# A change to a kernel

A Trainium2 kernel in raw Bass. Each change is traced through the code before it is run; then its result is given, and at the end why.

## The inputs

The reference program's inputs, by name, type and shape:

~~~text
L0_attn_a_x: float32 [8, 512, 256]
L0_attn_a_Wq: float32 [256, 256]
L0_attn_a_Wk: float32 [256, 256]
L0_attn_a_Wv: float32 [256, 256]
L0_attn_a_Wo: float32 [256, 256]
L0_attn_a_Wbeta: float32 [16, 256]
L0_attn_a_rms_weight: float32 [256]
L0_attn_b_wq: float32 [256, 256]
L0_attn_b_bq: float32 [256]
L0_attn_b_wk: float32 [256, 256]
L0_attn_b_bk: float32 [256]
L0_attn_b_wv: float32 [256, 256]
L0_attn_b_bv: float32 [256]
L0_attn_b_wo: float32 [256, 256]
L0_attn_b_bo: float32 [256]
L0_ffn_W_exp: float32 [256, 1024]
L0_ffn_b_exp: float32 [1024]
L0_ffn_up_weights: float32 [10, 512, 2, 2]
L0_ffn_up_bias: float32 [1024]
L0_ffn_down_weights: float32 [10, 512, 2, 2]
L0_ffn_W_con: float32 [1024, 256]
L0_ffn_b_con: float32 [256]
L0_ffn_down_bias: float32 [256]
L1_attn_a_log_dt: float32 [256]
L1_attn_a_log_A_real: float32 [256, 32]
L1_attn_a_A_imag: float32 [256, 32]
L1_attn_a_C_real: float32 [256, 32]
L1_attn_a_C_imag: float32 [256, 32]
L1_attn_a_W: float32 [256, 256]
L1_attn_a_b: float32 [256]
L1_attn_b_W_in: float32 [256, 1288]
L1_attn_b_conv_w: float32 [768, 4]
L1_attn_b_conv_b: float32 [768]
L1_attn_b_dt_bias: float32 [8]
L1_attn_b_A_log: float32 [8]
L1_attn_b_norm_w: float32 [512]
L1_attn_b_W_out: float32 [512, 256]
L1_ffn_weight: float32 [256, 256]
L1_ffn_gate_w: float32 [8, 256]
L1_ffn_lora_U: float32 [8, 16, 256]
L1_ffn_lora_V: float32 [8, 256, 16]
~~~

## The kernel

This version passes the check below. Parts that the changes do not touch are left out, as marked.

~~~python
from contextlib import ExitStack
import concourse.bass as bass
from concourse import mybir
ALU = mybir.AluOpType
ACT = mybir.ActivationFunctionType
F32 = mybir.dt.float32
F32R = mybir.dt.float32r
AX = mybir.AxisListType
P = 128
B, S, D = 8, 512, 256
TPB = S // P
NT = B * TPB
KD = D // P
# ... lines 14 to 16 left out
class Core:
    def __init__(self, nc, ctx):
        self.nc, self.ctx, self.sems = nc, ctx, []
        sb = self.sbuf
        self.X = sb("X", [P, NT, D])
        self.bn = sb("bn", [P, NT, 6])
        self.mv = sb("mv", [P, NT, 2])
        self.rstd = sb("rstd", [P, NT])
        self.shift = sb("shift", [P, NT])
# ... lines 26 to 35 left out
    def sbuf(self, name, shape, ctx=None):
        return (ctx or self.ctx).enter_context(self.nc.sbuf_tensor(name, shape, F32))
    def halves(self, name, shape, ctx=None):
        return (ctx or self.ctx).enter_context(self.nc.sbuf_tensor(name, shape, F32R))
    def psum(self, name, shape, ctx=None):
        return (ctx or self.ctx).enter_context(self.nc.psum_tensor(name, shape, F32))
    def sem(self, name, ctx=None):
        handle = self.nc.alloc_semaphore(name)
        self.sems.append(handle)
        return handle
# ... lines 46 to 54 left out
        self.core = core
# ... lines 56 to 59 left out
        core = self.core
# ... lines 61 to 63 left out
        core = self.core
# ... lines 65 to 74 left out
def row_scales(nc, core, tag, aggregated=False, load=None):
# ... lines 76 to 88 left out
class Butterfly:
    def __init__(self, nc, core, sources):
        self.sources = sources
        self.offset = nc.sbuf_base
# ... lines 93 to 96 left out
        self.loaded = core.sem("bf_loaded")
# ... lines 98 to 102 left out
        self.up_d = nc.dram_tensor("bf_up_dram", [P, KD, HID], F32).ap()
        self.down_d = nc.dram_tensor("bf_down_dram", [P, HID // P, D], F32).ap()
# ... lines 105 to 108 left out
    def bring_back(self, sp, n):
        to, src = ((self.up, self.up_d), (self.down, self.down_d))[n]
# ... lines 111 to 124 left out
    def run(self, nc, pool):
# ... lines 126 to 135 left out
        for n in range(2 * NSTAGE):
            up = n < NSTAGE
            rows = [self.up[:, 0, :], self.up[:, 1, :], self.up_b[:, 0, :]] if up else [
# ... lines 139 to 158 left out
def ffn_prepare(nc, core, bf, up_bias, b_con, down_bias):
    with ExitStack() as ctx:
# ... lines 161 to 163 left out
        loaded = core.sem("fp_loaded")
# ... lines 165 to 169 left out
        NH = HID // P
        @block.sync
        def _(sp):
            sp.dma_start(bf.bias_h[:], up_bias).then_inc(ub_in, 16)
# ... lines 174 to 201 left out
class FeedForward:
    NH = HID // P
    RING = 4
    TWICE = 8
    def __init__(self, nc, core, bf, tag, tile, h_lo, psT, psH, psY, back=()):
        self.nc, self.core, self.bf, self.back = nc, core, bf, back
        self.shared = len(psT) == 1
        self.psT, self.psH, self.psY = psT + psY[1:] if self.shared else psT, psH, psY
        NH = self.NH
# ... lines 211 to 213 left out
        self.xn = tile("xn", [P, TPB, D], F32)
# ... lines 215 to 219 left out
        sem = lambda n: core.sem(f"{tag}_{n}")
        self.xn_done, self.xb_done, self.tr_done = sem("xn_done"), sem("xb_done"), sem("tr_done")
# ... lines 222 to 228 left out
    def tensor(self, pe, between):
        nc, psT, psH, psY, NH = self.nc, self.psT, self.psH, self.psY, self.NH
        def turn(b):
            for k in range(KD):
# ... lines 233 to 236 left out
                for j in range(TPB):
                    if k == 0:
                        pe.wait_ge(self.xn_done, TPB * b + j + 1)
# ... lines 240 to 242 left out
        def expand(b, m):
            if NH * b + m >= 2:
                pe.wait_ge(self.h_done, NH * b + m - 1)
            cols = slice(m * P, (m + 1) * P)
# ... lines 247 to 252 left out
        def contract(b, j):
# ... lines 254 to 257 left out
            rows = slice(j * P, (j + 1) * P)
# ... lines 259 to 279 left out
    def scalar(self, act, between):
        nc, core, psT, psH, NH = self.nc, self.core, self.psT, self.psH, self.NH
        def normalize(b, j):
            if b and j == 0:
                act.wait_ge(self.tr_done, KD * b)
            t = TPB * b + j
            nc.scalar.activation(self.xn[:, j, :], core.X[:, t, :], ACT.Identity, bias=core.shift[:, t:t + 1],
                                 scale=core.rstd[:, t:t + 1]).then_inc(self.xn_done, 1)
        def take_turned(b):
            for k in range(KD):
# ... lines 290 to 292 left out
                nc.scalar.activation(self.x_hi[:, k, :], psT[k], ACT.Identity).then_inc(self.x_hi_done, 1)
# ... lines 294 to 296 left out
        for b in range(B):
            for m in range(NH):
# ... lines 299 to 302 left out
                gelu = lambda out: nc.scalar.activation(out, psH[m % 2], ACT.Gelu, bias=self.bf.bias_h[:, m:m + 1])
# ... lines 304 to 307 left out
                gelu(self.h[:, n % self.RING, :]).then_inc(self.h_done, 1)
# ... lines 309 to 313 left out
    def vector(self, dve, between, after_rows=lambda b, j: None):
        nc, core, bf, psT, psY, NH = self.nc, self.core, self.bf, self.psT, self.psY, self.NH
        tt = nc.vector.tensor_tensor
        def split_up(k):
            nc.vector.tensor_copy(self.up_hi[:, k, :], bf.up[:, k, :]).then_inc(self.up_hi_done, 1)
            dve.wait_ge(self.up_hi_done, k + 1)
            tt(self.up_lo[:, k, :], bf.up[:, k, :], self.up_hi[:, k, :], ALU.subtract).then_inc(self.up_done, 1)
        def split_down(n):
            half = slice(n * NH // 2, (n + 1) * NH // 2)
            nc.vector.tensor_copy(self.down[:, half, 0, :], bf.down[:, half, :]).then_inc(self.down_hi_done, 1)
            dve.wait_ge(self.down_hi_done, n + 1)
            tt(self.down[:, half, 1, :], bf.down[:, half, :], self.down[:, half, 0, :],
               ALU.subtract).then_inc(self.down_done, 1)
        def rest_of_turned(b):
            for k in range(KD):
                dve.wait_ge(self.x_hi_done, KD * b + k + 1)
                tt(self.x_lo[:, k, :], psT[k], self.x_hi[:, k, :], ALU.subtract).then_inc(self.x_lo_done, 1)
        def parts_of_hidden(b, m):
# ... lines 332 to 336 left out
            tt(self.h_lo[:, m, :], self.h[:, n % self.RING, :], self.h_hi[:, m, :],
               ALU.subtract).then_inc(self.h_lo_done, 1)
        def add_rows(b, j):
            t = TPB * b + j
            dve.wait_ge(self.xn_done, t + 1)
            tt(core.X[:, t, :], core.X[:, t, :], bf.bias_y[:], ALU.add).then_inc(self.xb_done, 1)
            dve.wait_ge(self.y_ps, t + 1)
            dve.wait_ge(self.xb_done, t + 1)
            tt(core.X[:, t, :], psY[j % 2][:, 0:D], core.X[:, t, :], ALU.add).then_inc(self.x_done, 1)
            dve.wait_ge(self.x_done, t + 1)
            nc.vector.bn_stats(core.bn[:, t, :], core.X[:, t, :]).then_inc(self.bn_done, 1)
        for loaded in self.back[0:1]:
# ... lines 349 to 352 left out
        for loaded in self.back[1:2]:
# ... lines 354 to 401 left out
        self.loaded = core.sem("mx_loaded")
# ... lines 403 to 408 left out
def mixture_stage(nc, core, mx, tag, beside=None, out=None):
    with ExitStack() as ctx:
        ER = E_LORA * R_LORA
        G = E_LORA
        xn = core.sbuf(f"{tag}_xn", [P, TPB, D], ctx)
# ... lines 414 to 422 left out
        sem = lambda n: core.sem(f"{tag}_{n}", ctx)
        xn_done, tr_done, xnT_done, tg_ps, b_ps, max_done, shifted, exp_done = (
            sem("xn_done"), sem("tr_done"), sem("xnT_done"), sem("tg_ps"), sem("b_ps"), sem("max_done"),
# ... lines 426 to 435 left out
        if out is not None:
            @block.sync
            def _(sp):
                to = out.rearrange("b (t p) d -> p (b t) d", p=P)
                for n in range(2 * B):
                    sp.wait_ge(x_done, n + 1)
                    sp.dma_start(to[:, 2 * n:2 * n + 2, :], core.X[:, 2 * n:2 * n + 2, :]).then_inc(stored, 16)
                sp.wait_ge(stored, 16 * 2 * B)
        @block.scalar
        def _(act):
            def normalize(b):
                if b:
                    act.wait_ge(tr_done, KD * b)
                for j in range(TPB):
                    t = TPB * b + j
                    nc.scalar.activation(xn[:, j, :], core.X[:, t, :], ACT.Identity, bias=core.shift[:, t:t + 1],
                                         scale=core.rstd[:, t:t + 1]).then_inc(xn_done, 1)
            def copy_turned(b):
                for k in range(KD):
# ... lines 455 to 457 left out
                    nc.scalar.activation(xnT[:, b % 2, k, :], psT[k][:], ACT.Identity).then_inc(xnT_done, 1)
# ... lines 459 to 461 left out
            for b in range(B):
# ... lines 463 to 471 left out
                nc.scalar.activation(tgT[:], psT[0][:], ACT.Identity).then_inc(tgT_done, 1)
        @block.tensor
        def _(pe):
            def turn(b):
                for k in range(KD):
# ... lines 477 to 480 left out
                    for j in range(TPB):
                        if k == 0:
                            pe.wait_ge(xn_done, TPB * b + j + 1)
# ... lines 484 to 530 left out
        def _(dve):
            def add_rows(b, h):
                t = TPB * b + 2 * h
                dve.wait_ge(y_ps, 2 * b + h + 1)
                dve.wait_ge(xn_done, TPB * (b + 1))
                nc.vector.tensor_tensor(core.X[:, t:t + 2, :], psB[:, b % 2, h], core.X[:, t:t + 2, :],
                                        ALU.add).then_inc(x_done, 1)
            def statistics(b):
                if out is not None:
                    return
                for j in range(TPB):
                    dve.wait_ge(x_done, 2 * b + j // 2 + 1)
                    nc.vector.bn_stats(core.bn[:, TPB * b + j, :], core.X[:, TPB * b + j, :]).then_inc(bn_done, 1)
# ... lines 544 to 547 left out
            for b in range(B):
                dve.wait_ge(tg_ps, b + 1)
                nc.vector.tensor_reduce(gmax[:], pair[:, :, :, ER:], AX.X, ALU.max).then_inc(max_done, 1)
# ... lines 551 to 553 left out
                nc.vector.tensor_tensor(gate[:], pair[:, :, :, ER:], spread(gmax[:], [P, 2, 2, G], 3),
                                        ALU.subtract).then_inc(shifted, 1)
# ... lines 556 to 558 left out
                nc.vector.tensor_reduce(gsum[:], gate4, AX.X, ALU.add).then_inc(sum_done, 1)
# ... lines 560 to 579 left out
CPT = P // NMODE
NMT = D // CPT
NJ = 32
NI = S // NJ
NF = S // P
HB = S // 2
NFT = HB // P
ROUND = 1.5 * 2.0 ** 23
PI = 3.141592653589793
class LongConv:
    def __init__(self, nc, core, ctx, sources):
        self.sources = sources
        self.fwd = core.sbuf("lc_fwd", [P, TPB, S], ctx)
        self.fwd_in, self.loaded = core.sem("lc_fwd_in"), core.sem("lc_loaded")
    def allocate_spectrum(self, core, ctx):
        right = lambda n, s: ctx.enter_context(core.nc.sbuf_tensor(n, s, F32, side="right"))
        self.k = right("lc_k", [P, 2, NFT, 4, D])
# ... lines 597 to 602 stand in the diff
        _, inv, w_t, b = self.sources
        sp.dma_start(self.inv[:], inv.rearrange("(k p) n -> p k n", p=P)).then_inc(self.loaded, 16)
        sp.dma_start(self.w[:], w_t.rearrange("(k p) n -> p k n", p=P)).then_inc(self.loaded, 16)
        sp.dma_start(self.b[:], b.unsqueeze(0).broadcast_to([P, D])).then_inc(self.loaded, 16)
class ConvTaps:
    DT, AR, DR, DI, MAG, SIN, COS, TURN, RN, FR, ABS, T0, T1, NRE, NIM, DEN = range(16)
    LDT, LAR, AIM, CRE, CIM = range(5)
    EXPS, DECAYS, ROOTS, POWERS, TAPS = 2, 5, 11, 14, 22
    RATES, MAGS, PHASES, TURNS, SPREAD, READY = 7, 9, 12, 17, 48, 52
    def __init__(self, nc, core, ctx, lc, sources):
        self.lc, self.sources = lc, sources
        self.par = core.sbuf("ck_par", [P, 5, NMT], ctx)
# ... lines 615 to 626 left out
        self.loaded = core.sem("ck_loaded")
# ... lines 628 to 635 left out
    def tensor(self, nc, pe, b, m):
# ... lines 637 to 642 left out
        for t in range(m * per, (m + 1) * per):
            strip = slice(t % TPB * NJ, (t % TPB + 1) * NJ)
# ... lines 645 to 649 left out
    def move_taps(self, nc, act):
        act.wait_ge(self.k_ps, 1)
        to = self.kT.rearrange("p k (u q c) -> p q u k c", q=TPB, c=CPT)
        taps = self.psK[:].rearrange("p u (r k c) -> p r u k c", r=TPB, c=CPT)
        for q in range(TPB):
            for r in range(TPB):
                nc.scalar.activation(to[r * NJ:(r + 1) * NJ, q], taps[q * NJ:(q + 1) * NJ, r],
                                     ACT.Identity).then_inc(self.kT_done, 1)
    def load(self, sp):
# ... lines 659 to 662 left out
        self.lc.load_forward(sp)
    def spread_taps(self, nc, act, q):
        f = (self.f_re, self.f_im)[q]
        to = self.fm[:, q].rearrange("p t (i c) -> p t i c", c=CPT)
        for c in range(CPT):
            nc.scalar.activation(to[:, :, :, c], f[:], ACT.Identity, scale=self.chan[:, c:c + 1]).then_inc(self.act_n, 1)
    def scalar(self, nc, act, b):
# ... lines 670 to 681 left out
        if b == 2:
            act.wait_ge(self.vec, self.PHASES)
            a(v[:, self.SIN, :], v[:, self.FR, :], ACT.Sin, scale=2 * PI).then_inc(self.act_n, 1)
            a(v[:, self.ABS, :], v[:, self.FR, :], ACT.Abs).then_inc(self.act_n, 1)
            a(f[:, 2, :], f[:, 0, :], ACT.Sin, scale=2 * PI).then_inc(self.act_n, 1)
            a(f[:, 3, :], f[:, 0, :], ACT.Abs).then_inc(self.act_n, 1)
            act.wait_ge(self.act_n, self.ROOTS - 2)
            a(v[:, self.COS, :], v[:, self.ABS, :], ACT.Sin, scale=-2 * PI,
              bias=self.half_pi[:]).then_inc(self.act_n, 1)
            a(f[:, 3, :], f[:, 3, :], ACT.Sin, scale=-2 * PI, bias=self.half_pi[:]).then_inc(self.act_n, 1)
        if b == 3:
# ... lines 693 to 695 left out
            a(g_im[:], g_im[:], ACT.Sin, scale=2 * PI).then_inc(self.act_n, 1)
            a(g_re[:], g_re[:], ACT.Sin, scale=-2 * PI, bias=self.half_pi[:]).then_inc(self.act_n, 1)
# ... lines 698 to 703 left out
    def vector(self, nc, dve, b, j):
# ... lines 705 to 753 left out
        if b == 2 and j > 2:
            step(tt(g_im[:, half(j - 3)], g_im[:, half(j - 3)], g_re[:, half(j - 3)], ALU.subtract))
# ... lines 756 to 780 left out
        if at == (4, 2):
            step(tt(self.f_re[:], f3[0], f3[1], ALU.subtract))
# ... lines 783 to 786 left out
        if at == (5, 0):
            step(stt(self.f_im[:], f3[0], -1.0, f3[1], ALU.mult, ALU.subtract))
# ... lines 789 to 795 left out
def conv_spectra(nc, core, lc, ck, scales_tag):
    with ExitStack() as ctx:
        kT = ck.kT
        psF = core.psum("cs_psF", [P, 2, 512], ctx)
        f_ps = core.sem("cs_f_ps", ctx)
        f_out = core.sem("cs_f_out", ctx)
        scales = RowScales(core, scales_tag, ctx)
        block = ctx.enter_context(nc.Block())
        @block.sync
        def _(sp):
            lc.load(sp)
        @block.tensor
        def _(pe):
            pe.wait_ge(lc.fwd_in, 16)
            pe.wait_ge(ck.kT_done, TPB * TPB)
            for m in range(2 * NF):
                if m >= 2:
                    pe.wait_ge(f_out, m - 1)
                h = m // NF
                taps = range(TPB) if h else range(TPB // 2)
                for k in taps:
                    row = k if h else k + TPB // 2
                    last = nc.tensor.matmul(psF[:, m % 2, 0:D], lc.fwd[:, row, (m % NF) * P:(m % NF + 1) * P],
                                            kT[:, k, :], start=(k == 0), stop=(k == taps[-1]))
                last.then_inc(f_ps, 1)
# ... lines 821 to 826 stand in the diff
            for m in range(2 * NF):
                h, c, ft = m // NF, m % NF // NFT, m % NFT
                k = lc.k[:, h, ft]
                src = psF[:, m % 2, 0:D]
                dve.wait_ge(f_ps, m + 1)
                if c == 0:
                    nc.vector.tensor_copy(k[:, 0, :], src)
                    nc.vector.tensor_copy(k[:, 3, :], src).then_inc(f_out, 1)
# ... lines 835 to 848 stand in the diff
        sem = lambda n: core.sem(f"{tag}_{n}", ctx)
# ... lines 850 to 891 stand in the diff
                if i == 0 and u == 0:
                    pe.wait_ge(lc.loaded, 48)
                pe.wait_ge(y_done, 8 * (i + 1))
                pe.wait_ge(g_done, max(4 * i + u - 1, 0))
                for blk in range(2):
                    for n, (c, ft) in enumerate((c, ft) for c in range(2) for ft in range(NFT)):
                        last = nc.tensor.matmul(psY[:, u % 2, blk * HB:(blk + 1) * HB],
                                                y[:, i % 2, blk, ft, c, b * D + dk * P:b * D + (dk + 1) * P],
# ... lines 900 to 911 stand in the diff
                    if i < PAIRS:
                        transform(i, s)
                    if i:
                        inverse(i - 1, s)
                    if i and s == 2:
                        project(i - 1, 0)
                    if i > 1 and s == 0:
                        project(i - 2, 1)
            project(PAIRS - 1, 1)
        @block.gpsimd
        def _(pool):
            def add(out, a, b):
                return nc.gpsimd.tensor_tensor(out, a, b, ALU.add)
            for i in range(PAIRS):
                for s, (ft, blk) in enumerate(steps):
                    halves = lambda q: prod[:, s % 2, q].rearrange("p r c b d -> p r c (b d)")
                    pool.wait_ge(prod_done, 4 * i + s + 1)
                    if i >= 2 and s == 0:
                        pool.wait_ge(c_ps, 4 * (i - 1))
                    if blk == 0:
                        add(y[:, i % 2, 0, ft], halves(0)[:, :, 0], halves(0)[:, :, 1]).then_inc(y_done, 2)
                        add(y[:, i % 2, 1, ft], halves(1)[:, :, 0], halves(1)[:, :, 1]).then_inc(part_done, 1)
                    else:
                        add(part[:], halves(0)[:, :, 0], halves(0)[:, :, 1]).then_inc(part_done, 1)
                        pool.wait_ge(part_done, 2 * (2 * i + ft + 1))
                        add(y[:, i % 2, 1, ft], y[:, i % 2, 1, ft], part[:]).then_inc(y_done, 2)
                for b in range(2):
                    for t in tiles(i, b):
                        if t == 2 * i * TPB:
                            pool.wait_ge(xn_done, 8 * (i + 1))
                            pool.wait_ge(lc.loaded, 48)
                        add(core.X[:, t, :], core.X[:, t, :], lc.b[:]).then_inc(xb_done, 1)
        @block.vector
        def _(dve):
            def products(i, s):
                ft, blk = steps[s]
                dve.wait_ge(f_ps, 4 * i + s + 1)
# ... lines 949 to 952 left out
                for q in range(2 - blk):
                    for r in range(2):
                        last = nc.vector.tensor_tensor(
                            prod[:, s % 2, q, r], psF[:, s % 2].rearrange("p c (b d) -> p c b d", b=2),
                            lc.k[:, q, ft, 2 * r:2 * r + 2, :].unsqueeze(2).broadcast_to([P, 2, 2, D]), ALU.mult)
                last.then_inc(prod_done, 1)
            def update(i, b):
                dve.wait_ge(o_ps, 2 * i + b + 1)
                for j, t in enumerate(tiles(i, b)):
                    dve.wait_ge(xb_done, t + 1)
                    nc.vector.tensor_tensor(core.X[:, t, :], psO[:, j // 2, j % 2, :], core.X[:, t, :],
                                            ALU.add).then_inc(x_done, 1)
                for t in tiles(i, b):
                    dve.wait_ge(x_done, t + 1)
                    nc.vector.bn_stats(core.bn[:, t, :], core.X[:, t, :]).then_inc(bn_done, 1)
# ... lines 968 to 977 stand in the diff
                        update(i - 2, 1)
            update(PAIRS - 1, 1)
def conv_constants():
    import numpy as np
    l = np.arange(-HB, HB)[:, None]
    f = np.arange(HB)[None, :]
    turn = np.pi * (((2 * f + 1) * l) % (2 * S)) / S
    fwd = np.concatenate([np.cos(turn), -np.sin(turn)], 1)
    inv = fwd[HB:].T / HB
    index = np.concatenate([np.arange(NJ), NJ * np.arange(NI).reshape(TPB, NI // TPB).T.reshape(-1)])
    chan = np.arange(P)[:, None] // NMODE == np.arange(CPT)[None, :]
    return [np.ascontiguousarray(a.astype(np.float32)) for a in (fwd, inv, index, chan)]
NH = 16
HD = D // NH
PAD = 32
HPT = P // PAD
NG_H = NH // HPT
# ... lines 995 to 1000 left out
def distance_attention_stage(nc, core, bf, tag, wq, wk, bq, bk, wv, bv, wo, bo, sel):
    with ExitStack() as ctx:
        sbf = lambda n, s: core.sbuf(f"{tag}_{n}", s, ctx)
        sb16 = lambda n, s: ctx.enter_context(nc.sbuf_tensor(f"{tag}_{n}", s, BF16))
        parts_d = nc.dram_tensor(f"{tag}_parts_dram", [B * 2 * KD * 3, P, S], BF16).ap()
        lens_d = nc.dram_tensor(f"{tag}_lens_dram", [B, 3, 2 * NH, S], BF16).ap()
# ... lines 1007 to 1013 left out
        sq = bf.up[:].rearrange("p k (a s) -> p (k a) s", s=S)
        xn = bf.up[:, 0, :].rearrange("p (j d) -> p j d", d=D)
        oT = bf.down[:].rearrange("p (g two) d -> p g (two d)", two=2)
        xnT = sbf("xnT", [P, KD, S])
        raw = sbf("raw", [P, S])
        rest = sbf("rest", [P, S])
        parts = sb16("parts", [P, 2, 3, S])
        lens = sb16("lens", [P, 3, S])
        stack = sb16("stack", [P, 2, 2, HPT, S])
        va = sbf("va", [P, 2, TPB, NH * VW + PAD - VW])
        at_dist = nc.sbuf_base
        dist = sbf("dist", [P, 2, HPT, TPB, S])
        mq = sbf("mq", [P, 2, HPT, TPB])
        at_weights = nc.sbuf_base
        pT = sbf("pT", [P, HPT, 2, 2, S])
# ... lines 1029 to 1033 left out
        psO = core.psum(f"{tag}_psO", [P, 512], ctx)
        free = dist[:, 1].rearrange("p i q s -> p (i q s)")
        sq0 = free[:, 0:2 * KD * S].rearrange("p (k s) -> p k s", s=S)
        xn0 = free[:, 2 * KD * S:2 * KD * S + TPB * D].rearrange("p (j d) -> p j d", d=D)
        word, half = 4, HPT * TPB * S * 4
        at_rows = at_dist + half + (2 * KD * S + TPB * D) * word
        places = {"up_hi": at_weights, "up_lo": at_weights + KD * HID * word, "down": at_weights + 2 * KD * HID * word,
                  "h_hi": at_dist, "h_lo": at_dist + half // 2, "xn": at_rows, "x_hi": at_rows + TPB * D * word,
                  "x_lo": at_rows + (TPB * D + KD * S) * word, "h": at_rows + (TPB * D + 2 * KD * S) * word}
        tile = lambda n, shape, dtype: nc.alloc_sbuf_tensor_at(f"f1_{n}", shape, dtype, offset=places[n])
        ffn = FeedForward(nc, core, bf, "f1", tile, places["h_lo"], [psO[:]], [psT[:, 0, n, :] for n in range(2)],
                          [psT[:, 1, n, :] for n in range(2)])
        sem = lambda n: core.sem(f"{tag}_{n}", ctx)
        loaded, va_set, nbq_done = sem("loaded"), sem("va_set"), sem("nbq_done")
        ring_in, ring_out = sem("ring_in"), sem("ring_out")
        xn_done, sq_done, first_done, rest_done, second_done, split_done = (
            sem("xn_done"), sem("sq_done"), sem("first_done"), sem("rest_done"), sem("second_done"), sem("split_done"))
# ... lines 1051 to 1121 left out
        def _(sp):
# ... lines 1123 to 1133 left out
            def store(b, p):
                sp.wait_ge(split_done, at(b, NPR, p + 1))
                core.behind(sp)
                sp.dma_start(parts_d[bass.ds(at(b, NPR * 3, p * 3), 3)].rearrange("k p s -> p k s"),
                             parts[:, p % 2]).then_inc(parts_out[p % 2], 16)
# ... lines 1139 to 1193 left out
        def _(pe):
# ... lines 1195 to 1198 left out
            def score(b, own, g, i, q):
                to, gg = fill(b, ("s", g, i, q)), g % NG_H
# ... lines 1201 to 1228 left out
            def turn_rows(b, own, k):
                to = fill(b, ("trx", k))
                if k == 0:
                    pe.wait_ge(xn_done, at(own, TPB, TPB))
                for j in range(TPB):
                    rows = (xn0 if b is None else xn)[:, j, k * P:(k + 1) * P]
                    last = turn(to[:, j * P:(j + 1) * P], rows, core.ident[:])
                last.then_inc(ring_in, 1)
            def project(b, p):
                to = fill(b, ("pj", p))
# ... lines 1239 to 1243 left out
            def lengths(b, own):
                to = fill(b, ("len",))
# ... lines 1246 to 1250 left out
            def project_v(b, j):
                to = fill(b, ("v", j))
# ... lines 1253 to 1256 left out
            def out_turn(b, own, j):
                to = fill(b, ("ot", j))
# ... lines 1259 to 1263 left out
            def out_turn_back(b, j):
                to = fill(b, ("tb", j))
# ... lines 1266 to 1269 left out
            def out_project(b, j):
                to = fill(b, ("y", j))
# ... lines 1272 to 1405 left out
        def _(act):
            a = nc.scalar.activation
            def normalise(b):
                core.apart(act)
                for j in range(TPB):
                    t = at(b, TPB, j)
                    a((xn0 if b[0] is None and b[1] == 0 else xn)[:, j, :], core.X[:, t, :], ACT.Identity, bias=core.shift[:, bass.ds(t, 1)],
                      scale=core.rstd[:, bass.ds(t, 1)]).then_inc(xn_done, 1)
# ... lines 1414 to 1506 left out
        def _(dve):
            tt, copy, ts = nc.vector.tensor_tensor, nc.vector.tensor_copy, nc.vector.tensor_scalar
            def scale(first, end, n):
# ... lines 1510 to 1528 left out
            def take_projection(b, own, p):
# ... lines 1530 to 1532 left out
                scale, bias = (-2.0, nbq[:, p:p + 1]) if p < KD else (1.0, bqk[:, 1, p - KD:p - KD + 1])
# ... lines 1534 to 1696 left out
        self.loaded = core.sem("sw_loaded")
# ... lines 1698 to 1706 left out
def state_space_stage(nc, core, tag, sw):
    with ExitStack() as ctx:
# ... lines 1709 to 1711 left out
        xn = sbf("xn", [P, TPB, D])
# ... lines 1713 to 1734 left out
        psY = core.psum(f"{tag}_psY", [P, 512], ctx)
        psO = core.psum(f"{tag}_psO", [P, 512], ctx)
        sem = lambda n: core.sem(f"{tag}_{n}", ctx)
        loaded, cleared, scaled = sw.loaded, sem("cleared"), sem("scaled")
        a_exp = sem("a_exp")
        xn_done, tr_done, xnT_done = sem("xn_done"), sem("tr_done"), sem("xnT_done")
        p_ps, p_done, tap, conv_done, silu_done = sem("p_ps"), sem("p_done"), sem("tap"), sem("conv_done"), sem("silu_done")
        dt_ps, dt_step, dt_act, cs_ps = sem("dt_ps"), sem("dt_step"), sem("dt_act"), sem("cs_ps")
        x_ps, g_ps, c_ps = sem("x_ps"), sem("g_ps"), sem("c_ps")
        xdt_done, xdec_done, g_done, l_done, lexp_done, m_done = (
# ... lines 1745 to 1749 left out
        yT_ps, yT_done, o_ps, x_done = sem("yT_ps"), sem("yT_done"), sem("o_ps"), sem("x_done")
# ... lines 1751 to 1897 left out
        def _(act):
            a = nc.scalar.activation
            def normalise(b):
                if b:
                    act.wait_ge(tr_done, b * KD)
                for j in range(TPB):
                    t = b * TPB + j
                    a(xn[:, j, :], core.X[:, t, :], ACT.Identity, bias=core.shift[:, t:t + 1],
                      scale=core.rstd[:, t:t + 1]).then_inc(xn_done, 1)
# ... lines 1907 to 1945 left out
            def back(b, u, more):
# ... lines 1947 to 1951 left out
                def decays(n):
# ... lines 1953 to 1955 left out
                    for h in range(HM):
                        last = a(lt[:, n % 2, h, :], psC[:, h // 4, (h % 4) * P:(h % 4 + 1) * P], ACT.Relu,
                                 bias=dv[:, CS, n, h:h + 1], scale=-1.0)
# ... lines 1959 to 2147 left out
CT = 16
# ... lines 2149 to 2151 left out
def delta_inputs(nc, core, tag, x, ident, w_qk, w_vb, feat, tok_nbk, beside, cleared):
    with ExitStack() as ctx:
# ... lines 2154 to 2157 left out
        xn = sbf("xn", [P, 4, D])
# ... lines 2159 to 2164 left out
        parts = [sbf(f"part{n}", [P, 2, 4, P // CT, 4, CT]) for n in range(4)]
# ... lines 2166 to 2169 left out
        sem = lambda n: core.sem(f"{tag}_{n}", ctx)
        qk_in, vb_in = sem("qk_in"), sem("vb_in")
        xn_done, tr_done, xnT_done = sem("xn_done"), sem("tr_done"), sem("xnT_done")
# ... lines 2173 to 2196 left out
        def _(sp):
# ... lines 2198 to 2206 left out
            rows = tok_nbk.rearrange("(j p) g i f -> j p i g f", p=P)
# ... lines 2208 to 2488 left out
def delta_scan(nc, core, tag, kx, feat, tok_nbk, wo, rms_w, masks, beside):
    with ExitStack() as ctx:
        sbf = lambda n, s: core.sbuf(f"{tag}_{n}", s, ctx)
        G, Q, H = 4, 32, 2
# ... lines 2493 to 2529 left out
        psO = psDO[0][:, 256:512].rearrange("p (j g t) -> p j g t", j=G, g=G)
        psM = [ps(f"psM{h}", [P, 2, G, G // H, Q])[:, 0] for h in range(H)]
        al = ps("al", [P, 512])
        psY = ps("psY", [P, 512])
        sem = lambda n: core.sem(f"{tag}_{n}", ctx)
        masks_in, loaded, wo_done, eps_set, cleared, zeroed = (
            sem("masks_in"), sem("loaded"), sem("wo_done"), sem("eps_set"), sem("cleared"), sem("zeroed"))
# ... lines 2537 to 2539 left out
        x_ps, q_ps, b_ps, w_ps, o1_ps, e_ps, m_ps, o_ps, y_ps = (
            sem("x_ps"), sem("q_ps"), sem("b_ps"), sem("w_ps"), sem("o1_ps"), sem("e_ps"), sem("m_ps"),
            sem("o_ps"), sem("y_ps"))
# ... lines 2543 to 2558 left out
        def _(sp):
# ... lines 2560 to 2567 left out
            def load_kx(c):
                for h in range(2 * G):
                    rows = slice(h * HD, (h + 1) * HD)
                    sp.dma_start(flat(kx[rows, h]), k_d[c][rows].rearrange("p j n -> p (j n)")).then_inc(kx_in, 16)
# ... lines 2572 to 2586 left out
            def turn(ch, more):
# ... lines 2588 to 2597 left out
                ch.wait(sp, o_ps, 1, 0)
# ... lines 2599 to 2624 left out
        def _(pe):
# ... lines 2626 to 2640 left out
            def within(ch):
# ... lines 2642 to 2646 left out
                last.then_inc(o_ps, 1)
# ... lines 2648 to 2742 left out
        def _(act):
# ... lines 2744 to 2754 left out
            def keys(ch):
# ... lines 2756 to 2758 left out
                a(split(wg[:, :, 1, :]), ng[ch.n // 2 % 2][:, :, ch.u], ACT.Identity).then_inc(wn_done, 1)
                ch.wait(act, q_ps, 1, 0)
                for e in range(2):
                    a(split(nbm[:, :, e, :]), ng[ch.n // 2 % 2][:, :, ch.u], ACT.Identity, scale=par[:, e:e + 1]).then_inc(nbm_done, 1)
            def take_out(ch):
                pos = ch.cc * CT
                ch.wait(act, o_ps, 1, 1)
                a(oTb[:, ch.j % 2, :, pos:pos + CT], psO.rearrange("p j g t -> p (j g) t"),
                  ACT.Identity).then_inc(oe_done, 1)
            def tile_ready(y, u, back):
# ... lines 2769 to 2771 left out
                a(oT[:, u], src, ACT.Identity).then_inc(oT_done, 1)
                a(osq[:, u], src, ACT.Square).then_inc(osq_done, 1)
            def root(y, u):
                y.wait(act, y_ps, 1, 1)
                a(r[:, u:u + 1], (psY, al)[u][:, D:D + 1], ACT.Sqrt, scale=1.0 / D, bias=eps6[:]).then_inc(root_done, 1)
            def turn(ch, more):
                ch.wait(act, wt_done, 1, 1)
                ch.wait(act, w_ps, 1, 0)
                for e in range(2):
                    a(wtm[:, :, e, :], wg[:, :, 0, :], ACT.Identity, scale=par[:, e:e + 1]).then_inc(wtm_done, 1)
# ... lines 2782 to 2784 left out
                a(window(pb, 7, [[8, 6], [48, 13]]), window(bg, 3 * Q + 2, [[1, 6], [Q, 13]]),
                  ACT.Identity).then_inc(pb_done, 1)
                a(window(pb, 14 * 48 + 15, [[16, 8], [128, 7]]), window(bg, 9 * Q + 8, [[1, 8], [Q, 7]]),
                  ACT.Identity).then_inc(pb_done, 1)
# ... lines 2789 to 2821 left out
        def _(dve):
# ... lines 2823 to 2833 left out
            def solve(ch):
# ... lines 2835 to 2837 left out
                for p in range(CT // 2):
                    s, lo = 2 * p, 2 * p + 1
# ... lines 2840 to 2845 left out
                    else:
# ... lines 2847 to 2855 left out
                        red(window(al, at(lo, s), [[AL + 1, nx], [AL, nt]]),
                            window(pb, first - s, [[row + col, nx], [row, nt], [1, s + 1]]), AX.X, ALU.add).then_inc(sol, 1)
                        n += 1
                    if nx == 2:
                        step(n)
                        own_col = window(al, at(lo + 1, lo), [[AL, nt - 1], [1, 1]])
                        stt(own_col, window(bg, CT + s + (lo + 1) * Q, [[Q, nt - 1], [1, 1]]),
                            window(al, at(lo, s), [[1, 1]]), own_col, ALU.mult, ALU.add).then_inc(sol, 1)
# ... lines 2864 to 2883 left out
            def turn(ch, more):
# ... lines 2885 to 2891 left out
                if ch.n:
                    ch.wait(dve, x_ps, 1, 1)
                    tt(residual, vT[:, :, ch.u], psX, ALU.subtract).then_inc(wt_done, 1)
# ... lines 2895 to 2914 left out
                ch.wait(dve, o_ps, 1, 0)
# ... lines 2916 to 2940 left out
def hybrid_layers_program(nc, x, ident, w_qk, w_vb, d_wo, rms_w, par, before, own,
                          w_exp, b_exp, w_con_t, up_w, down_w, up_bias, b_con, down_bias,
                          wq, wk, bq, bk, wv, bv, a_wo, bo, sel,
                          fwd, inv, conv_wt, conv_bias, modes, index, chan,
                          weight_t, gate_t, u_t, v,
                          w_in, conv_w, conv_b, dt_bias, a_log, norm_w, w_out, upto, out):
    with ExitStack() as ctx:
        core = Core(nc, ctx)
        tok_nbk = nc.dram_tensor("tok_nbk", [S, 4, 4, P], F32).ap()
        feat = [nc.dram_tensor(f"feat_{n}", [S // CT // 2, P, 4, P], F32).ap() for n in ("k", "q", "nbk", "v")]
        with ExitStack() as ffn_ctx:
            core.ctx = ffn_ctx
            bf = Butterfly(nc, core, [w_exp, b_exp, w_con_t, up_w, down_w])
            core.ctx = ctx
            with ExitStack() as delta_ctx:
                bf.allocate_folding(core, delta_ctx)
                kx = core.sbuf("ds_kx", [P, 8, 4, 2, 4, CT], delta_ctx)
                delta_inputs(nc, core, "di", x, ident, w_qk, w_vb, feat, tok_nbk, bf, kx)
                delta_scan(nc, core, "ds", kx, feat, tok_nbk, d_wo, rms_w, (par, before, own), bf)
                ffn_prepare(nc, core, bf, up_bias, b_con, down_bias)
            row_scales(nc, core, "r1")
            distance_attention_stage(nc, core, bf, "a1", wq, wk, bq, bk, wv, bv, a_wo, bo,
                                     sel)
            row_scales(nc, core, "r3", True)
            core.clear_semaphores()
            lc = LongConv(nc, core, ffn_ctx, (fwd, inv, conv_wt, conv_bias))
            with ExitStack() as taps_ctx:
                ck = ConvTaps(nc, core, taps_ctx, lc, (modes, index, chan))
# ... lines 2969 to 2975 stand in the diff
        sw = StateSpaceWeights(core, w_in, conv_w, conv_b, dt_bias, a_log, norm_w, w_out, upto)
        mixture_stage(nc, core, mx, "m1", sw)
        row_scales(nc, core, "r6", True)
        state_space_stage(nc, core, "s1", sw)
        row_scales(nc, core, "r7")
        mixture_stage(nc, core, mx, "m2", out=out)
def kernel(**inputs):
    import numpy as np
    import concourse.bacc as _bacc
    from concourse import mybir as _mybir
    from concourse.bass_utils import run_bass_kernel_spmd as _run
# ... lines 2987 to 2991 left out
    par, before, own = delta_constants()
    fwd, inv, index, chan = conv_constants()
    sel = attention_constants()
    laid = dict(
# ... lines 2996 to 3002 left out
        sel=sel, fwd=fwd, inv=inv, conv_wt=c("W").T, conv_bias=c("b"),
# ... lines 3004 to 3023 left out
~~~

## The check

Each version is built for the chip and then run in the instruction-level simulator with its race detector on. The run must end, and the outputs must be finite and agree with the reference within bounds. A version can fail by a data race, a semaphore race, a deadlock, NaN or inf, wrong values, a read of memory that it has not written, or a refusal by the build. The simulator fills memory that was never written with NaN and refuses most reads of bytes that still belong to an earlier tile.

## Change 1, to the kernel above

~~~diff
--- before.py
+++ after.py
@@ -597,6 +597,22 @@
         self.inv = right("lc_inv", [P, NF, HB])
         self.w = right("lc_w", [P, KD, D])
         self.b = right("lc_b", [P, D])
+        parts = lambda n, s: ctx.enter_context(core.nc.sbuf_tensor(n, s, F32R, side="right"))
+        self.fwd_hi, self.fwd_lo = parts("lc_fwd_hi", [P, TPB // 2, S]), parts("lc_fwd_lo", [P, TPB // 2, S])
+        self.w_hi, self.w_lo = parts("lc_w_hi", [P, KD, D]), parts("lc_w_lo", [P, KD, D])
+        self.fwd_hi_done, self.fwd_done = core.sem("lc_fwd_hi_done"), core.sem("lc_fwd_done")
+        self.w_hi_done, self.w_done = core.sem("lc_w_hi_done"), core.sem("lc_w_done")
+    def high_parts(self, nc, act):
+        act.wait_ge(self.fwd_in, 16)
+        nc.scalar.activation(self.fwd_hi[:], self.fwd[:, TPB // 2:, :], ACT.Identity).then_inc(self.fwd_hi_done, 1)
+        act.wait_ge(self.loaded, 48)
+        nc.scalar.activation(self.w_hi[:], self.w[:], ACT.Identity).then_inc(self.w_hi_done, 1)
+    def low_parts(self, nc, dve):
+        dve.wait_ge(self.fwd_hi_done, 1)
+        nc.vector.tensor_tensor(self.fwd_lo[:], self.fwd[:, TPB // 2:, :], self.fwd_hi[:],
+                                ALU.subtract).then_inc(self.fwd_done, 1)
+        dve.wait_ge(self.w_hi_done, 1)
+        nc.vector.tensor_tensor(self.w_lo[:], self.w[:], self.w_hi[:], ALU.subtract).then_inc(self.w_done, 1)
     def load_forward(self, sp):
         sp.dma_start(self.fwd[:], self.sources[0].rearrange("(k p) n -> p k n", p=P)).then_inc(self.fwd_in, 16)
     def load(self, sp):
@@ -821,6 +837,7 @@
         @block.scalar
         def _(act):
             scales.scalar(nc, act)
+            lc.high_parts(nc, act)
         @block.vector
         def _(dve):
             scales.vector(nc, dve, aggregated=True)
@@ -835,14 +852,20 @@
                 else:
                     nc.vector.tensor_scalar(k[:, 1, :], src, -1.0, None, ALU.mult)
                     nc.vector.tensor_copy(k[:, 2, :], src).then_inc(f_out, 1)
-def conv_stage(nc, core, lc, tag):
+                if m == NF:
+                    lc.low_parts(nc, dve)
+def conv_stage(nc, core, lc, bf, tag):
     with ExitStack() as ctx:
         PAIRS = B // 2
-        xn = core.sbuf(f"{tag}_xn", [P, 2, TPB, 2, D], ctx)
+        xn = core.sbuf(f"{tag}_xn", [P, 2, 2, D], ctx)
+        xn_hi = core.halves(f"{tag}_xn_hi", [P, 2, TPB, 2, D], ctx)
+        xn_lo = core.halves(f"{tag}_xn_lo", [P, 2, TPB, 2, D], ctx)
         prod = core.sbuf(f"{tag}_prod", [P, 2, 2, 2, 2, 2, D], ctx)
         part = core.sbuf(f"{tag}_part", [P, 2, 2 * D], ctx)
         y = core.sbuf(f"{tag}_y", [P, 2, 2, NFT, 2, 2 * D], ctx)
-        g = core.sbuf(f"{tag}_g", [P, 2, 2, KD, S], ctx)
+        g = core.sbuf(f"{tag}_g", [P, 2, S], ctx)
+        g_hi = nc.alloc_sbuf_tensor_at(f"{tag}_g_hi", [P, 2, KD, S], F32R, offset=bf.offset)
+        g_lo = nc.alloc_sbuf_tensor_at(f"{tag}_g_lo", [P, 2, KD, S], F32R, offset=bf.offset + 2 * KD * S * 4)
         psF = core.psum(f"{tag}_psF", [P, 2, 2, 512], ctx)
         psY = core.psum(f"{tag}_psY", [P, 2, 512], ctx)
         psO = core.psum(f"{tag}_psO", [P, 2, 2, D], ctx)
@@ -850,42 +873,57 @@
         xn_done, f_ps, prod_done, part_done, y_done, c_ps, g_done, o_ps, xb_done, x_done, bn_done = (
             sem("xn_done"), sem("f_ps"), sem("prod_done"), sem("part_done"), sem("y_done"), sem("c_ps"),
             sem("g_done"), sem("o_ps"), sem("xb_done"), sem("x_done"), sem("bn_done"))
+        xn_lo_done, g_lo_done = sem("xn_lo_done"), sem("g_lo_done")
         block = ctx.enter_context(nc.Block())
         steps = [(ft, blk) for ft in range(NFT) for blk in range(2)]
         tiles = lambda i, b: [(i * 2 + b) * TPB + j for j in range(TPB)]
         @block.scalar
         def _(act):
-            def normalize(i):
-                if i >= 2:
+            def normalize(i, k):
+                if i >= 2 and k == 0:
                     act.wait_ge(f_ps, 4 * (i - 1))
-                for k in range(TPB):
-                    for b in range(2):
-                        t = (i * 2 + b) * TPB + k
-                        nc.scalar.activation(xn[:, i % 2, k, b, :], core.X[:, t, :], ACT.Identity,
-                                             bias=core.shift[:, t:t + 1],
-                                             scale=core.rstd[:, t:t + 1]).then_inc(xn_done, 1)
-            normalize(0)
-            for i in range(PAIRS):
-                if i + 1 < PAIRS:
-                    normalize(i + 1)
-                for u in range(2 * KD):
-                    b, k = u // KD, u % KD
-                    act.wait_ge(c_ps, 4 * i + u + 1)
-                    if i >= 2:
-                        act.wait_ge(o_ps, 2 * (i - 2) + b + 1)
-                    nc.scalar.activation(g[:, i % 2, b, k, :], psY[:, u % 2, :], ACT.Gelu).then_inc(g_done, 1)
+                if TPB * i + k >= 2:
+                    act.wait_ge(xn_lo_done, TPB * i + k - 1)
+                for b in range(2):
+                    t = (i * 2 + b) * TPB + k
+                    for to in (xn[:, k % 2, b, :], xn_hi[:, i % 2, k, b, :]):
+                        last = nc.scalar.activation(to, core.X[:, t, :], ACT.Identity, bias=core.shift[:, t:t + 1],
+                                                    scale=core.rstd[:, t:t + 1])
+                    last.then_inc(xn_done, 1)
+            def gelu(i, u):
+                b, k = u // KD, u % KD
+                act.wait_ge(c_ps, 4 * i + u + 1)
+                if 4 * i + u >= 2:
+                    act.wait_ge(g_lo_done, 4 * i + u - 1)
+                nc.scalar.activation(g[:, u % 2, :], psY[:, u % 2, :], ACT.Gelu)
+                if i and k == 0:
+                    act.wait_ge(o_ps, 2 * (i - 1) + b + 1)
+                nc.scalar.activation(g_hi[:, b, k, :], psY[:, u % 2, :], ACT.Gelu).then_inc(g_done, 1)
+            for k in range(TPB):
+                normalize(0, k)
+            for i in range(PAIRS + 1):
+                for s in range(4):
+                    if i + 1 < PAIRS:
+                        normalize(i + 1, s)
+                    if i:
+                        gelu(i - 1, s)
         @block.tensor
         def _(pe):
             def transform(i, s):
                 ft, blk = steps[s]
                 pe.wait_ge(prod_done, max(4 * i + s - 1, 0))
+                if i == 0 and s == 0:
+                    pe.wait_ge(lc.fwd_done, 1)
                 for c in range(2):
+                    out, m = psF[:, s % 2, c, :], c * NFT + ft
                     for k in range(2):
-                        pe.wait_ge(xn_done, 8 * i + 4 * blk + 2 * (k + 1))
-                        m = c * NFT + ft
-                        last = nc.tensor.matmul(psF[:, s % 2, c, :], lc.fwd[:, TPB // 2 + k, m * P:(m + 1) * P],
-                                                xn[:, i % 2, 2 * blk + k].rearrange("p b d -> p (b d)"),
-                                                start=(k == 0), stop=(k == 1))
+                        pe.wait_ge(xn_lo_done, 4 * i + 2 * blk + k + 1)
+                        hi = xn_hi[:, i % 2, 2 * blk + k].rearrange("p b d -> p (b d)")
+                        lo = xn_lo[:, i % 2, 2 * blk + k].rearrange("p b d -> p (b d)")
+                        cols = slice(m * P, (m + 1) * P)
+                        nc.tensor.matmul(out, lc.fwd_hi[:, k, cols], hi, start=(k == 0), stop=False)
+                        nc.tensor.matmul(out, lc.fwd_hi[:, k, cols], lo, start=False, stop=False)
+                        last = nc.tensor.matmul(out, lc.fwd_lo[:, k, cols], hi, start=False, stop=(k == 1))
                 last.then_inc(f_ps, 1)
             def inverse(i, u):
                 b, dk = u // KD, u % KD
@@ -900,12 +938,17 @@
                                                 lc.inv[:, c * NFT + ft, :], start=(n == 0), stop=(n == 2 * NFT - 1))
                 last.then_inc(c_ps, 1)
             def project(i, b):
-                pe.wait_ge(g_done, 4 * i + KD * (b + 1))
+                pe.wait_ge(g_lo_done, 4 * i + KD * (b + 1))
                 pe.wait_ge(x_done, 4 * (2 * i + b))
+                if i == 0 and b == 0:
+                    pe.wait_ge(lc.w_done, 1)
                 for j in range(TPB):
+                    out, rows = psO[:, j // 2, j % 2, :], slice(j * P, (j + 1) * P)
                     for k in range(KD):
-                        last = nc.tensor.matmul(psO[:, j // 2, j % 2, :], g[:, i % 2, b, k, j * P:(j + 1) * P],
-                                                lc.w[:, k, :], start=(k == 0), stop=(k == KD - 1))
+                        nc.tensor.matmul(out, g_hi[:, b, k, rows], lc.w_hi[:, k, :], start=(k == 0), stop=False)
+                        nc.tensor.matmul(out, g_hi[:, b, k, rows], lc.w_lo[:, k, :], start=False, stop=False)
+                        last = nc.tensor.matmul(out, g_lo[:, b, k, rows], lc.w_hi[:, k, :],
+                                                start=False, stop=(k == KD - 1))
                 last.then_inc(o_ps, 1)
             for i in range(PAIRS + 1):
                 for s in range(4):
@@ -968,10 +1011,26 @@
                 for t in tiles(i, b):
                     dve.wait_ge(bn_done, t + 1)
                     nc.vector.bn_aggr(core.mv[:, t, :], core.bn[:, t, :])
+            def rest_of_rows(i, k):
+                dve.wait_ge(xn_done, 8 * i + 2 * (k + 1))
+                if i >= 2 and k == 0:
+                    dve.wait_ge(f_ps, 4 * (i - 1))
+                nc.vector.tensor_tensor(xn_lo[:, i % 2, k], xn[:, k % 2], xn_hi[:, i % 2, k],
+                                        ALU.subtract).then_inc(xn_lo_done, 1)
+            def rest_of_gelu(i, u):
+                dve.wait_ge(g_done, 4 * i + u + 1)
+                nc.vector.tensor_tensor(g_lo[:, u // KD, u % KD, :], g[:, u % 2, :], g_hi[:, u // KD, u % KD, :],
+                                        ALU.subtract).then_inc(g_lo_done, 1)
+            for k in range(TPB):
+                rest_of_rows(0, k)
             for i in range(PAIRS + 1):
                 for s in range(4):
                     if i < PAIRS:
                         products(i, s)
+                    if i + 1 < PAIRS:
+                        rest_of_rows(i + 1, s)
+                    if i:
+                        rest_of_gelu(i - 1, s)
                     if i and s == 3:
                         update(i - 1, 0)
                     if i > 1 and s == 1:
@@ -2969,7 +3028,7 @@
                 ffn_stage(nc, core, bf, "f2", ck)
                 lc.allocate_spectrum(core, ffn_ctx)
                 conv_spectra(nc, core, lc, ck, "r4")
-            conv_stage(nc, core, lc, "c1")
+            conv_stage(nc, core, lc, bf, "c1")
         core.clear_semaphores()
         mx = MixtureWeights(nc, core)
         row_scales(nc, core, "r5", True, lambda sp: mx.load(sp, weight_t, gate_t, u_t, v))
~~~

### Trace

**Step 1. Hunks.**
- H1: adds right-side F32R tiles `fwd_hi/lo` [P,2,512] and `w_hi/lo` [P,2,256], four semaphores, `high_parts` (ScalarE), `low_parts` (VectorE).
- H2: calls `high_parts` after `scales.scalar`.
- H3: calls `low_parts` at `m == NF`. `xn` shrinks to a ring [P,2,2,D], `g` to [P,2,S]. Adds `xn_hi/lo`, and `g_hi/g_lo` placed at `bf.offset`.
- H4: adds `xn_lo_done`, `g_lo_done`; per-k `normalize`, per-u `gelu`; three matmuls per k into `psF`.
- H5: `project` waits on `g_lo_done` and `w_done`; three matmuls per k into `psO`.
- H6: `rest_of_rows`, `rest_of_gelu` on VectorE.
- H7: passes `bf`.

**Step 2. The split in `conv_spectra`.** `fwd_hi` is written after `fwd_in >= 16`, and `w_hi` after `loaded >= 48`, which is all three DMAs of `load`. `low_parts` waits on `fwd_hi_done` and `w_hi_done`. Can this cycle? VectorE runs `scales.vector` first, so `scales.scalar` can finish, and `high_parts` then needs only DMAs. TensorE stalls on `f_out` meanwhile but ScalarE needs nothing from it. The bodies of `RowScales` are left out. No cycle follows from the printed lines.

**Step 3. Operands.** ScalarE and VectorE write F32R into SBUF, and a `subtract` reads F32 and F32R, all from partition 0. No DMA has an F32R destination, so no cast is required of the SP queue. Each new matmul has two F32R operands, K=128, M=128, N=512 (`psF`, one bank) or N=256 (`psO`). GpSimd reads none of the new tiles.

**Step 4. Space per partition.** New right tiles: 4+4+2+2 = 12 KiB. Stage: `xn` 16→4, `xn_hi/lo` +32, `g` 16→4, net +8 KiB. Printed total in `conv_stage`: X 32, `fwd` 8, `k` 16, `inv` 4, `w` 2, `b` 1, new 12, stage 4+32+32+4+16+4 = 92, giving 167 KiB, plus `bf.up` and `bf.down`. With `sq` viewing `up` as 2·KD rows of S, HID is 1024, so these are 8 KiB each: 183 KiB against about 208. Some of the other `Core` tiles and the other `Butterfly` tiles are left out, so the sum cannot be completed.

**Step 5. `g_hi/g_lo` over `bf`.** Each is 2·2·512·4 = 8192 bytes; `g_lo` starts at `bf.offset + 8192`. Together 16 KiB, the size of `up` plus `down`. The allocation lines after `self.offset = nc.sbuf_base` are left out. The last printed user, `ffn_stage(..., "f2")`, is two stages earlier. Is each byte written under its new name before a read? `gelu` writes `g_hi[:, b, k]`, `rest_of_gelu` writes `g_lo[:, b, k]`, and `project(i,b)` waits `g_lo_done >= 4i+2(b+1)`, covering u=2b and 2b+1. Yes.

**Step 6. The `xn` ring.** Let n = 4i+k. `normalize` writes `xn[:, k%2]`, last read by `rest_of_rows` n−2, whose increment is number n−1; the wait is `xn_lo_done >= n-1`. For n=2: 1; n=15: 14. `xn_done` still rises twice per k, so `rest_of_rows` waiting `8i+2(k+1)` matches, total 32, and the GpSimd wait `8(i+1)` stands.

The write to `xn` carries no increment; only the following `xn_hi` write does. Does that increment cover it? The Trainium skill, "PSUM — Partial Sum Buffer", states that the ScalarE queue is strict FIFO and that an increment on an engine instruction fires at its completion. The reader is on another engine and waits on the later instruction, so this is no same-engine read-after-write. The order rests on that FIFO statement.

**Step 7. `xn_hi/lo` reuse.** Slot i%2 is last read by `transform(i-2, ·)`. `f_ps >= 4(i-1)` is waited at k=0 on both ScalarE and VectorE: i=2 gives 4, i=3 gives 8. Later k follow on the same queue. `transform` waits `xn_lo_done >= 4i+2blk+k+1`, the row `2*blk+k`; this implies `xn_done`, so `hi` is written too.

**Step 8. `g`, `g_hi`, `g_lo` reuse.** `g[:, u%2]` waits `g_lo_done >= 4i+u-1`, the reader two steps back. `g_hi[:, b, k]` was read by `rest_of_gelu(i-1,u)`, increment 4i+u−3, also covered, and by `project(i-1,b)`, increment 2(i−1)+b+1, waited at k=0; k=1 follows. For i=1, b=1: `o_ps >= 2`. `g_lo` is overwritten after `g_done >= 4i+u+1`, which comes after that `o_ps` wait. The removed `i >= 2` wait on `o_ps` is thus replaced by a tighter one.

**Step 9. PSUM.** Both Gelu reads of `psY[:, u%2]` precede `g_done`, and `inverse` waits `g_done >= 4i+u-1`. Only ScalarE reads `psY`. In `psF`, each c has its own bank, with `start` on the first of six matmuls. In `psO`, j=0,1 share a bank but j=0 finishes its six matmuls before j=1 starts; the Trainium skill, same page, says the start clears bits, not data. The dropped lo·lo term is second order.

**Step 10. Deadlock, by (round i, step s).** TensorE: `transform(i,s)`, `inverse(i-1,s)`, `project(i-1,0)` at s=2, `project(i-2,1)` at s=0. VectorE: `products`, `rest_of_rows(i+1,s)`, `rest_of_gelu(i-1,s)`, `update`.
- Prologue: `normalize(0,2)` needs `rest_of_rows(0,0)`, which needs `normalize(0,0)` only.
- `transform(i,·)` needs rows from round i−1.
- `normalize(i+1,0)` needs `f_ps >= 4i`, from round i−1; `normalize(i+1,s)` needs VectorE two steps back.
- `gelu(i-1,s)` needs `inverse(i-1,s)`, same step. At s=0 it needs `project(i-2,0)`, from step (i−1,2). At s=2 it needs `project(i-2,1)`, step (i,0), which needs `rest_of_gelu(i-2,3)` and `update(i-2,0)`, both VectorE (i−1,3).
- `project(i-1,0)` at (i,2) needs `rest_of_gelu(i-1,1)` at (i,1), and `x_done >= 8(i-1)` from `update(i-2,1)` at (i,1). That update needs `project(i-2,1)` at (i,0).
- `inverse(i-1,0)` needs `y_done >= 8i`: GpSimd round i−1 products, all VectorE round i−1. GpSimd first waited `xn_done >= 8(i-1)` and `c_ps >= 4(i-2)`, both from earlier rounds.
- `products` waits in lines 949 to 952, which are left out.
- `update(i-1,0)` at (i,3) needs `xb_done` from GpSimd round i−1, which needs `xn_done >= 8i`, ScalarE (i−1,3).
- Tail: `project(3,1)` needs `g_lo_done >= 16`, reached at (4,3), and `x_done >= 28` from `update(3,0)`; then `update(3,1)` runs.

Every wait points to an earlier step or to an earlier engine in the same step.

**Step 11. Semaphores.** Each new semaphore has one incrementing engine with unit steps. `fwd_done` and `w_done` rise in `conv_spectra` and are waited in `conv_stage`, before the printed `clear_semaphores()`; the six added names follow an earlier clear. GpSimd's write to `core.X` follows `xn_done >= 8(i+1)`, after both reads per tile.

**Step 12. Weighing.** No printed line gives a race, cycle or unwritten read. Open points are the SBUF total (a refusal, met first if real), the layout behind `bf.offset`, and F32R accuracy. The riskiest new access is the single-buffered `g_hi` overwrite, closed by `act.wait_ge(o_ps, 2 * (i - 1) + b + 1)`. The forecast is a pass.

Verdict before the run: it passes the check (chance of passing: 72 in 100).

### Result

The version passed the check. It also gave the right result on a Trainium2 chip.

## Why change 1 passed

A near version deadlocked:

~~~text
DeadlockException: Deadlock detected!
simulate(): machine quiescent with 8 timeline(s) still parked — deadlock:
  Core 0: DVE waits for ACT, ACT waits for DVE.
  The program has branches, so an instruction said to be still to come may never run.
  Core 0: DVE is stuck at I-24867 (EventSemaphore, just before kernel.py:1015): c1_xn_done (Sem137) is 16 and must be >= 18. ACT I-23983 (Activation, kernel.py:891) would add 1, but comes 7 instructions after I-23974, where ACT is stuck; 15 more instructions would add to it.
[cut]
~~~

From that version to this one:

~~~diff
--- before.py
+++ after.py
@@ -880,29 +880,32 @@
         @block.scalar
         def _(act):
-            def normalize(i):
-                if i >= 2:
+            def normalize(i, k):
+                if i >= 2 and k == 0:
                     act.wait_ge(f_ps, 4 * (i - 1))
-                for k in range(TPB):
-                    if TPB * i + k >= 2:
-                        act.wait_ge(xn_lo_done, TPB * i + k - 1)
-                    for b in range(2):
-                        t = (i * 2 + b) * TPB + k
-                        for to in (xn[:, k % 2, b, :], xn_hi[:, i % 2, k, b, :]):
-                            last = nc.scalar.activation(to, core.X[:, t, :], ACT.Identity, bias=core.shift[:, t:t + 1],
-                                                        scale=core.rstd[:, t:t + 1])
-                        last.then_inc(xn_done, 1)
-            normalize(0)
-            for i in range(PAIRS):
-                if i + 1 < PAIRS:
-                    normalize(i + 1)
-                for u in range(2 * KD):
-                    b, k = u // KD, u % KD
-                    act.wait_ge(c_ps, 4 * i + u + 1)
-                    if 4 * i + u >= 2:
-                        act.wait_ge(g_lo_done, 4 * i + u - 1)
-                    nc.scalar.activation(g[:, u % 2, :], psY[:, u % 2, :], ACT.Gelu)
-                    if i and k == 0:
-                        act.wait_ge(o_ps, 2 * (i - 1) + b + 1)
-                    nc.scalar.activation(g_hi[:, b, k, :], psY[:, u % 2, :], ACT.Gelu).then_inc(g_done, 1)
+                if TPB * i + k >= 2:
+                    act.wait_ge(xn_lo_done, TPB * i + k - 1)
+                for b in range(2):
+                    t = (i * 2 + b) * TPB + k
+                    for to in (xn[:, k % 2, b, :], xn_hi[:, i % 2, k, b, :]):
+                        last = nc.scalar.activation(to, core.X[:, t, :], ACT.Identity, bias=core.shift[:, t:t + 1],
+                                                    scale=core.rstd[:, t:t + 1])
+                    last.then_inc(xn_done, 1)
+            def gelu(i, u):
+                b, k = u // KD, u % KD
+                act.wait_ge(c_ps, 4 * i + u + 1)
+                if 4 * i + u >= 2:
+                    act.wait_ge(g_lo_done, 4 * i + u - 1)
+                nc.scalar.activation(g[:, u % 2, :], psY[:, u % 2, :], ACT.Gelu)
+                if i and k == 0:
+                    act.wait_ge(o_ps, 2 * (i - 1) + b + 1)
+                nc.scalar.activation(g_hi[:, b, k, :], psY[:, u % 2, :], ACT.Gelu).then_inc(g_done, 1)
+            for k in range(TPB):
+                normalize(0, k)
+            for i in range(PAIRS + 1):
+                for s in range(4):
+                    if i + 1 < PAIRS:
+                        normalize(i + 1, s)
+                    if i:
+                        gelu(i - 1, s)
         @block.tensor
         def _(pe):
~~~

The tightest place is the ScalarE–VectorE handshake that the new two-slot rings `xn` and `g` create. The rule comes from the code: each engine blocks at its waits in the order written, so the increment that one engine waits for must not stand behind a wait of the other that needs the first engine to go on.

In the near version ScalarE's queue placed the four gelus of pair 0 before `normalize(2)`. VectorE's loop, which that diff leaves alone, orders `rest_of_rows(i + 1, s)` before `rest_of_gelu(i - 1, s)`. At i=1, s=0 it waits `8 * 2 + 2 * 1` = 18, while two pairs had raised `xn_done` to 16: the message's "is 16 and must be >= 18". The pending adder plus "15 more" make 16, total 32.

The printed message does not name ScalarE's wait. It says that ACT waits for DVE and is stuck at I-23974. With `xn_done` at 16, `normalize(1)` is finished, and the next ScalarE wait on a VectorE count is `act.wait_ge(g_lo_done, 4 * i + u - 1)` at i=0, u=2, needing 1 from `rest_of_gelu(0, 0)`, which stands behind VectorE's blocked wait. Before the change `normalize` and Gelu waited only on TensorE counts, so the block order could not form this cycle.

Here `normalize(i + 1, s)` precedes `gelu(i - 1, s)` in each step, mirroring VectorE: `normalize(2, 0)` needs only `f_ps >= 4` and `xn_lo_done >= 7`, both from round 0. No chip run of the near version is shown.

The trace in hindsight. The forecast was right. Step 10 decided it, ordering waits by round and step; it matched `normalize(i+1,s)` against VectorE, but for the steady rounds it did not list the two waits that formed the near version's cycle, `rest_of_rows` on `xn_done` and Gelu on `g_lo_done`. A slip in step 10: "GpSimd first waited `xn_done >= 8(i-1)` and `c_ps >= 4(i-2)`, both from earlier rounds". For i=2 the values are 8 and 0, but the `c_ps` wait applies only from GpSimd round 2, so round 1 has none; the order is unaffected. Step 10 also places `xn_done >= 8i` at "ScalarE (i−1,3)"; `normalize(i-1, 3)` runs at step (i−2,3), or in the prologue for i=1, which is earlier still. Step 4 miscounted `y`: [P, 2, 2, NFT, 2, 2 * D] in fp32 is 32 KiB, not 16, so the stage is 108 KiB, the printed total 183 KiB, and 199 KiB with `up` and `down`, against about 208. Steps 2, 4, 5 and 10 rested on left-out lines (`RowScales`, the SBUF total, the layout at `bf.offset`, the waits of `products`); HID = 1024 was inferred. The pass settles space and the overlay, and the chip result settles F32R accuracy for these inputs.

To carry over. When a change adds a short ring between two engines so that each waits on the other, list both engines' loops step by step and check that no wait's incrementer stands behind a wait of the other engine that needs the first engine to go on.
